# A change to a kernel

A Trainium2 kernel in raw Bass. Each change is traced through the code before it is run; then its result is given, and at the end why.

## The inputs

From the reference program:

~~~python
kernel_name = 'mk_prb_d1_jaxref_r8_b80a78'
~~~

The reference program's inputs, by name, type and shape:

~~~text
L0_attn_x: float32 [2, 2048, 128]
L0_attn_W_spin: float32 [128, 128]
L0_attn_b_spin: float32 [128]
L0_attn_W_global: float32 [128, 128]
L0_attn_W_J: float32 [128, 128]
L0_attn_beta: float32 [1]
L0_ffn_Wg: float32 [16, 128]
L0_ffn_bg: float32 [16]
L0_ffn_Wgu: float32 [16, 128, 256]
L0_ffn_bgu: float32 [16, 256]
L0_ffn_Wd: float32 [16, 128, 128]
L0_ffn_bd: float32 [16, 128]
~~~

## The kernel

This version passes the check below. Parts that the changes do not touch are left out, as marked.

~~~python
from contextlib import ExitStack
import concourse.bass as bass
from concourse import mybir
F32 = mybir.dt.float32
F32R = mybir.dt.float32r
BF16 = mybir.dt.bfloat16
U32 = mybir.dt.uint32
I32 = mybir.dt.int32
ALU = mybir.AluOpType
ACT = mybir.ActivationFunctionType
AX = mybir.AxisListType
P = 128
EPS = 1e-5
LIMIT = 7.0
ALPHA = 1.702
def build(nc, x, W_spin, b_spin, W_global, W_J, beta, Wg, bg, Wgu, bgu, Wd, bd, out):
    NB, N, D = x.shape
    NE, _, F2 = Wgu.shape
    F = F2 // 2
    assert D == P and F == P and N == 2048 and NB == 2 and NE == 16
    TB = N // P
    NT = NB * TB
    CB = TB // 4
    NCH = NT // 4
    NSB = NCH
    STEPS = NSB * TB
    NSLOT_TILES = 2 * NT + NE
    NG = NSLOT_TILES // 4
    WC = F2 + D
    AC = D + NE
    SCALE = 1.0 / float(D) ** 0.5
    BIG = 3.0e38
    LAG = 2
    RING = 4
    MOE_AT = 5 * TB - 4
    x_v = x.rearrange("b (p t) d -> b p t d", p=P)
    out_v = out.rearrange("b (p t) d -> b p t d", p=P)
    slots_x = nc.dram_tensor("slots_x", [NSLOT_TILES * P, D], F32, kind="Internal").ap()
    slots_y = nc.dram_tensor("slots_y", [NSLOT_TILES * P, D], F32, kind="Internal").ap()
    b_d = nc.dram_tensor("b_d", [NE, 2 * D], F32, kind="Internal").ap()
    b_slots = nc.dram_tensor("b_slots", [2, NSLOT_TILES * D], F32, kind="Internal").ap()
    eid_d = nc.dram_tensor("eid_d", [NSLOT_TILES, 1], I32, kind="Internal").ap()
    slots_x_v = slots_x.rearrange("(s p) d -> p s d", p=P)
    slots_y_v = slots_y.rearrange("(s p) d -> p s d", p=P)
    with ExitStack() as ctx:
        def sb(name, shape, dt=F32):
            return ctx.enter_context(nc.sbuf_tensor(name, shape, dt))
        def over(*groups):
            for group in groups[:-1]:
                with ExitStack() as turn:
                    yield [turn.enter_context(nc.sbuf_tensor(*t)) for t in group]
            yield [sb(*t) for t in groups[-1]]
        def sem(name):
            return ctx.enter_context(nc.semaphore(name))
# ... lines 55 to 64 left out
        sl = sb("sl", [P, NT, AC])
        field, logit = sl[:, :, 0:D], sl[:, :, D:AC]
        (w3_st,), (ph,) = over((("w3_st", [P, 4, P], F32),), (("ph", [P, RING, 512], F32R),))
        (wg_f,), (pl,) = over((("wg_f", [NE, P], F32),), (("pl", [P, RING, 512], F32R),))
        (_, w_f), (w2,) = over((("w_pad", [P, NE, WC], F32), ("w_f", [P, NE, WC], F32)), (("w2", [P, 2, NE, WC], F32R),))
        wh, wl = w2[:, 0], w2[:, 1]
        wb = sb("wb", [P, 2, 512], F32R)
        xs = sb("xs", [P, 2, 4, D])
        oT, oT_part = sb("oT", [P, 512]), sb("oT_part", [P, 512])
        b_rows = sb("b_rows", [NSLOT_TILES, 2, D], F32R)
# ... lines 75 to 85 left out
        AE = sb("AE", [P, NB, D + 2])
# ... lines 87 to 110 left out
        b_st = th[0:NE, 0:WC]
        ohb = xs[:, 1].rearrange("p a d -> p (a d)").bitcast(BF16)[:, 0:NT * NE]
        mean_bc = wglT
        wgu0 = late[:].rearrange("p (e n) -> p e n", e=NE)
        bufs = [late[:, 512 * k:512 * k + 512] for k in range(8)]
        KEY, OH1, OH2, TOT, INC, RANK = (w.rearrange("p (t e) -> p t e", t=NT) for w in bufs[0:6])
        MASK = bufs[6].rearrange("p (e t) -> p e t", e=NE)
# ... lines 118 to 120 left out
        def slot_hl(k):
            return tuple(w[:, k].rearrange("p (a b) -> p a b", a=4) for w in (ph, pl))
        slotT = [slot_hl(0), slot_hl(1)]
        gatedT = [slot_hl(2), slot_hl(3)]
        PS = ctx.enter_context(nc.psum_tensor("PS", [P, 8, 512], F32))
        S = PS[:, 0:3]
        E = PS[:, 3]
        MX = PS[:, 4:6]
        O = PS[:, 6:8]
        T = MX
        ld_x = [sem(f"ld_x{c}") for c in range(NCH)]
        ld_w, ld_g, ld_o = sem("ld_w"), sem("ld_g"), sem("ld_o")
        ld_b, ld_e, ld_e0 = sem("ld_b"), sem("ld_e"), sem("ld_e0")
# ... lines 134 to 147 left out
        mean_in, mean_ready, o_kept = sem("mean_in"), sem("mean_ready"), sem("o_kept")
        tanh_ready, part_kept = sem("tanh_ready"), sem("part_kept")
        wfold, w_row, w_hi, w_lo = sem("wfold"), sem("w_row"), sem("w_hi"), sem("w_lo")
        b_one, bd_hi, bd_lo, bd_kept = sem("b_one"), sem("bd_hi"), sem("bd_lo"), sem("bd_kept")
        b_found, b_kept, b_in = sem("b_found"), sem("b_kept"), [sem("b_in0"), sem("b_in1")]
        eid_kept, cols_in, wb_clear = sem("eid_kept"), sem("cols_in"), sem("wb_clear")
        dlt, exp_dlt, share = sem("dlt"), sem("exp_dlt"), sem("share")
        oh_ready, routed, eid_ready, route_done = sem("oh_ready"), sem("routed"), sem("eid_ready"), sem("route_done")
        scat = [[sem(f"scat0_{q}") for q in range(4)], [sem("scat1")]]
        weights_in, w_kept, ones_in = sem("weights_in"), sem("w_kept"), sem("ones_in")
        route_dve, route_pool = sem("route_dve"), sem("route_pool")
        xg_in = [sem("xg_in0"), sem("xg_in1")]
        y_out, y_sum = [sem(f"y_out{n}") for n in range(3)], sem("y_sum")
        t_fill, t_hi, t_lo = sem("t_fill"), sem("t_hi"), sem("t_lo")
        gu_done, y_done = sem("gu_done"), sem("y_done")
        gate_ready, up_ready, ga_ready = sem("gate_ready"), sem("up_ready"), sem("ga_ready")
        th_ready, au_ready, y_ready, y_last = sem("th_ready"), sem("au_ready"), sem("y_ready"), sem("y_last")
        gat = [sem(f"gat{k}") for k in range(NSB - 1)]
        gat_half = [sem("gat_half0"), sem("gat_half1")]
        x_added, both_added, fin_ready = sem("x_added"), sem("both_added"), sem("fin_ready")
        stored = [sem(f"stored{k}") for k in range(NSB)]
        TURN_AT = {1 + 2 * i: 4 + i for i in range(4)}
        SPIN_AT = {4 + h: [(1, h)] for h in range(8)}
        GLOBAL_AT = {12: 0, 14: 1}
        COUNT_AT = {16: 0, 17: 1}
        ROW_HI_AT = {32 + c: c for c in range(CB)}
        ROW_LO_AT = {44 + c: c for c in range(CB)}
        WEIGHT_HI_AT = {20 + 2 * n: n for n in range(NE)}
        WEIGHT_LO_AT = {**{28 + n: (n,) for n in range(4)}, **{40 + n: (n,) for n in range(4, 8)},
                        **{60 + n: (8 + 2 * n, 9 + 2 * n) for n in range(4)}}
        def field_at(i):
            k, r = divmod(i - 24, TB)
            return (k, r // 2) if k >= 0 and r in (0, 2) and k != 7 else None
        def query_at(i):
            if i in (4 * TB - 1, 4 * TB + 12):
                return 6 if i == 4 * TB - 1 else None
            return i // TB + 2 if i % TB == 12 and i // TB + 2 < NSB else None
        s_order = [("T", 0), ("T", 1), ("T", 2), ("G", 0), ("T", 3), ("G", 1)]
        e_order = [("S", 0, h) for h in range(8)]
# ... lines 187 to 202 left out
        e_no = {u: n for n, u in enumerate(e_order)}
        def e_at(use):
            return O[:, 1] if use[0] == "S" and use[2] % 2 else E
        def e_before(use):
            n = e_no[use]
            odd = [use[0] == "S" and use[2] % 2 for use in e_order[:n + 1]]
            return max([m + 1 for m in range(n) if odd[m] == odd[n]], default=0)
        def mx_no(k, q):
            return k * 17 + q
        def maxima_at(j):
            return range(-(-4 * j // 3), -(-4 * (j + 1) // 3)) if j < 12 else ()
        def rows_fill(g):
            return g if isinstance(g, int) and g < 3 else 2 * g - 3
        def gated_fill(g):
            return g + NG if isinstance(g, int) and g >= NG - 3 else 2 * g + 4
        def bc(ap, shape, at):
            return ap.unsqueeze(at).broadcast_to(shape)
        def tiles4(ap):
            return ap.rearrange("p (a b) -> p a b", a=4)
        block = ctx.enter_context(nc.Block())
        @block.sync
        def _(sp):
            with nc.allow_non_contiguous_dma(reason="small vectors"):
                def load_x(c):
                    b, t = c // CB, 4 * (c % CB)
                    sp.dma_start(xn[:, 4 * c:4 * c + 4], x_v[b][:, t:t + 4]).then_inc(ld_x[c], 16)
                load_x(0)
                sp.dma_start(w3_st[:, 0], W_spin).then_inc(ld_w, 16)
                sp.dma_start(spinT[:, 0:1], b_spin.unsqueeze(1)).then_inc(ld_w, 16)
                sp.dma_start(w3_st[:, 1], W_J).then_inc(ld_w, 16)
                load_x(1)
# ... lines 234 to 243 left out
                sp.dma_start(w_f[:, :, 0:F2], Wgu.rearrange("e k n -> k e n")).then_inc(ld_e, 16)
                sp.dma_start(wgu0, Wgu[:, 0].partition_broadcast(P)).then_inc(ld_e0, 16)
                sp.dma_start(w_f[:, :, F2:WC], Wd.rearrange("e k n -> k e n")).then_inc(ld_e, 16)
                sp.wait_ge(consts, 10)
                sp.dma_start(
                    slots_x.rearrange("(p r) d -> p (r d)", p=P).rearrange("p (a n) -> p a n", n=4 * D),
                    bc(xs[:, 0].rearrange("p a d -> p (a d)"), [P, NSLOT_TILES // 4, 4 * D], 1)).then_inc(zeroed, 16)
                sp.wait_ge(b_one, 1)
                sp.wait_ge(wfold, 4)
                sp.dma_start(w_f[0:1, :, 0:F2], b_st[:, 0:F2]).then_inc(w_row, 16)
                sp.wait_ge(bd_hi, 1)
                sp.wait_ge(bd_lo, 1)
                sp.dma_start(b_d.rearrange("e (s n) -> e s n", s=2), b_rows[0:NE].bitcast(F32)).then_inc(bd_kept, 16)
                def tokens_in(k):
                    if k >= 2:
                        sp.wait_ge(x_added, k - 1)
                    sp.dma_start(xs[:, k % 2], x_v[k // CB][:, 4 * (k % CB):4 * (k % CB) + 4]).then_inc(ld_x[k], 16)
                sp.wait_ge(zeroed, 16)
                tokens_in(0)
                sp.wait_ge(e_fill, e_no["R", 1] + 1)
                tokens_in(1)
                sp.wait_ge(eid_ready, 1)
                sp.dma_start(eid_d, eid[0:NSLOT_TILES]).then_inc(eid_kept, 16)
                sp.wait_ge(eid_kept, 16)
                sp.dma_start(cols_of[:], eid_d.rearrange("(o g a) z -> o g (a z)", o=1, a=4)).then_inc(cols_in, 16)
                tokens_in(2)
                tokens_in(3)
                sp.wait_ge(b_found, 16)
                sp.dma_start(b_slots.rearrange("s (t n) -> t s n", t=NSLOT_TILES), b_rows[:].bitcast(F32)).then_inc(b_kept, 16)
                def bias_in(g, u):
                    if g >= 2:
                        sp.wait_ge(y_done, 2 * g - 2)
                    sp.dma_start(wb[0:2, u].bitcast(F32), b_slots[:, 512 * g:512 * g + 512]).then_inc(b_in[u], 16)
                sp.wait_ge(b_kept, 16)
                sp.wait_ge(wb_clear, 1)
                bias_in(0, 0)
                bias_in(1, 1)
                tokens_in(4)
                for s in scat[0]:
                    sp.wait_ge(s, 16 * NT // 4)
                sp.wait_ge(scat[1][0], 16 * NT)
                sp.wait_ge(s_fill, s_no["X", CB * TB - 1] + 1)
                for u in range(2):
                    sp.dma_start(xy[:, u], slots_x_v[:, 4 * u:4 * u + 4]).then_inc(xg_in[u], 16)
                def rows_in(g, u):
                    sp.wait_ge(t_fill, rows_fill(g) + 1)
                    sp.dma_start(xy[:, u], slots_x_v[:, 4 * g + 8:4 * g + 12]).then_inc(xg_in[u], 16)
                def results_out(n):
                    if n == NG - 2:
                        sp.wait_ge(y_last, 2)
                    elif n == NG - 1:
                        sp.wait_ge(y_last, 3)
                        sp.wait_ge(y_sum, NG - 1)
                    else:
                        sp.wait_ge(y_sum, n + 1)
                    sp.dma_start(slots_y_v[:, 4 * n:4 * n + 4], yr[:, n % 3, :, 0:D]).then_inc(y_out[n % 3], 16)
                for g in range(4):
                    rows_in(g, g % 2)
                for g in range(2, NG):
                    if g + 4 < NG:
                        rows_in(g + 2, g % 2)
                    bias_in(g, g % 2)
                    if g >= 3:
                        results_out(g - 3)
                for n in range(NG - 3, NG):
                    results_out(n)
                tokens_in(5)
                tokens_in(6)
                for k in range(NSB):
                    if k == 4:
                        tokens_in(7)
                    for h in range(2 if k == NSB - 1 else 1):
                        t = 4 * (k % CB) + 2 * h
                        n = 2 if k == NSB - 1 else 4
                        sp.wait_ge(fin_ready, k + 1 + h)
                        sp.dma_start(out_v[k // CB][:, t:t + n], made[:, k % 4, 2 * h:2 * h + n]).then_inc(stored[k], 16)
                for k in range(NSB):
                    sp.wait_ge(stored[k], 32 if k == NSB - 1 else 16)
        @block.gpsimd
        def _(pool):
            g = nc.gpsimd
            g.memset(ident[:], 0.0).then_inc(consts, 1)
# ... lines 326 to 336 left out
            g.iota(iot[:], [[1, NSLOT_TILES]], base=0, channel_multiplier=0).then_inc(consts, 1)
            g.memset(xs[:, 0], 0.0).then_inc(consts, 1)
            g.memset(nmz[:], 0.0).then_inc(consts, 1)
            g.memset(AE[:, :, D:D + 2], 0.0).then_inc(consts, 1)
# ... lines 341 to 345 left out
            def rows_hi(c):
                g.tensor_copy(rows[c // CB][:, 0, 4 * (c % CB):4 * (c % CB) + 4], xn[:, 4 * c:4 * c + 4]).then_inc(row_h[c // CB], 1)
            def rows_lo(c):
                b, t = c // CB, 4 * (c % CB)
                g.tensor_tensor(rows[b][:, 1, t:t + 4], xn[:, 4 * c:4 * c + 4], rows[b][:, 0, t:t + 4].bitcast(F32),
                                ALU.subtract).then_inc(row_l[b], 1)
            def rows_of(c):
                rows_hi(c)
                pool.wait_ge(row_h[0], c + 1)
                rows_lo(c)
            def scales(c):
                n, q = c - CB, slice(4 * c, 4 * c + 4)
                pool.wait_ge(dev_in, c + 1)
                g.tensor_scalar(mv[:, q, 1], mv[:, q, 1], EPS, None, ALU.add).then_inc(var_up, 1)
                g.tensor_scalar(mv[:, q, 0], mv[:, q, 0], -1.0, None, ALU.mult).then_inc(var_up, 1)
                pool.wait_ge(var_up, 2 * n + 2)
                g.tensor_tensor(rstd[:, q], mv[:, q, 1], nhalf[:], ALU.pow).then_inc(root, 1)
                pool.wait_ge(root, n + 1)
                g.tensor_tensor(shift[:, q], mv[:, q, 0], rstd[:, q], ALU.mult).then_inc(scale_ready, 1)
# ... lines 365 to 372 left out
            def fold(k):
                q = slice(k * NE // 4, (k + 1) * NE // 4)
                g.tensor_tensor(w_f[:, q, 0:F2], w_f[:, q, 0:F2], wgu0[:, q], ALU.subtract).then_inc(wfold, 1)
# ... lines 376 to 380 left out
            for c in range(6, NCH):
                scales(c)
                if c >= 6:
                    pool.wait_ge(scale_ready, c - CB + 1)
                    for t in range(4 * c, 4 * c + 4):
                        ins = g.tensor_scalar(xn[:, t, 1:D], xn[:, t, 1:D], rstd[:, t:t + 1], shift[:, t:t + 1], ALU.mult, ALU.add)
                    ins.then_inc(xn_ready[c], 1)
            pool.wait_ge(xn_ready[NCH - 1], 1)
# ... lines 389 to 391 left out
            g.memset(MASK, 1.0).then_inc(route_consts, 1)
            g.tensor_scalar(rev, iot[:, 0:NE], -1.0, float(NE), ALU.mult, ALU.add).then_inc(route_consts, 1)
            g.tensor_scalar(j128, iot[:, 0:NT], float(P), None, ALU.mult).then_inc(route_consts, 1)
            pool.wait_ge(route_consts, 2)
# ... lines 396 to 398 left out
            for b in range(NB):
# ... lines 400 to 403 left out
                if b:
                    pool.wait_ge(exp_dlt, 1)
                    g.tensor_scalar(mk[:, 7], mk[:, 5], 1.0, None, ALU.add).then_inc(share, 1)
                pool.wait_ge(route_dve, 3 * b + 3)
                g.tensor_tensor(oh3[:, tb], OH1[:, tb], OH2[:, tb], ALU.add).then_inc(oh_ready, 1)
            pool.wait_ge(share, 2)
            g.tensor_tensor(w12[:, 1], w12[:, 0], mk[:, 5], ALU.mult).then_inc(share, 1)
            INC_E, TOT_E = (w.rearrange("p (e t) -> p e t", e=NE) for w in (bufs[4], bufs[3]))
# ... lines 412 to 414 left out
            pool.wait_ge(route_pool, 5)
            g.tensor_tensor(INC_E, INC_E, bc(small[:, 4], flat, 2), ALU.add).then_inc(route_pool, 1)
            pool.wait_ge(route_dve, 9)
            g.tensor_tensor(KEY, OH1, RANK, ALU.mult).then_inc(route_pool, 1)
# ... lines 419 to 421 left out
            for c in range(2):
# ... lines 423 to 432 left out
                for q in range(4):
                    if c:
                        pool.wait_ge(scat[0][q], 16 * NT // 4)
                    part = slice(q * NT // 4, (q + 1) * NT // 4)
                    g.tensor_copy(xn[:, part, 0], w12[:, c, part]).then_inc(weights_in, 1)
                    pool.wait_ge(weights_in, 4 * c + q + 1)
                    for t in range(part.start, part.stop):
                        pool.indirect_dma_start(slots_x, bass.IndirectOffsetOnAxis(ap=posu[:, c, t:t + 1], axis=0),
                                                xn[:, t], None).then_inc(scat[c][0 if c else q], 16)
            def weights_out(n):
                u = n % 2
                pool.wait_ge(xg_in[u], 16 * (n // 2 + 1))
                g.tensor_copy(w_slot[:, n], xy[:, u, :, 0]).then_inc(w_kept, 1)
                pool.wait_ge(w_kept, n + 1)
                g.memset(xy[:, u, :, 0], 1.0).then_inc(ones_in, 1)
            def results_sum(n):
                pool.wait_ge(y_ready, 2 * n + 2)
                g.tensor_tensor(yr[:, n % 3, :, 0:D], yr[:, n % 3, :, 0:D], yr[:, n % 3, :, D:2 * D], ALU.add).then_inc(y_sum, 1)
            weights_out(0)
            weights_out(1)
            for n in range(NG):
                u = n % 2
                if n + 2 < NG:
                    weights_out(n + 2)
                pool.wait_ge(up_ready, n + 1)
                pool.wait_ge(gate_ready, n + 1)
                g.tensor_tensor(gu_sb[:, u, 1], gu_sb[:, u, 1], gu_sb[:, u, 0], ALU.mult).then_inc(au_ready, 1)
                if n >= 3:
                    results_sum(n - 3)
            results_sum(NG - 3)
            pool.wait_ge(y_ready, 2 * NG - 3)
            h1 = yr[:, (NG - 1) % 3, 2:4]
            g.tensor_tensor(h1[:, :, 0:D], h1[:, :, 0:D], h1[:, :, D:2 * D], ALU.add).then_inc(y_sum, 1)
            for n in range(3):
                pool.wait_ge(y_out[n], 16 * len(range(n, NG, 3)))
            def gather(k, c, t, done):
                pool.indirect_dma_start((made[:, k % 4], gy[:, k % 2])[c][:, t], None, slots_y,
                                        bass.IndirectOffsetOnAxis(ap=posu[:, c, 4 * k + t:4 * k + t + 1], axis=0)
                                        ).then_inc(done, 16)
            for k in range(NSB - 1):
                for c in range(2):
                    if c and k >= 2:
                        pool.wait_ge(both_added, k - 1)
                    if c == 0 and k >= 4:
                        pool.wait_ge(stored[k - 4], 16)
                    for t in range(4):
                        gather(k, c, t, gat[k])
            pool.wait_ge(stored[NSB - 5], 16)
            pool.wait_ge(both_added, NSB - 2)
            for h in range(2):
                for c in range(2):
# ... lines 484 to 486 left out
        def _(pe):
            mm, turn = nc.tensor.matmul, nc.tensor.transpose
            def three(o, ah, al, bh, bl, start=True, stop=True):
                mm(o, ah, bh, start=start, stop=False)
                mm(o, ah, bl, start=False, stop=False)
                return mm(o, al, bh, start=False, stop=stop)
            def s_bank(*use):
                n = s_no[use]
                if n >= 3:
                    pe.wait_ge(s_lo, n - 2)
                return S[:, n % 3]
            def e_bank(*use):
                if e_before(use):
                    pe.wait_ge(e_free, e_before(use))
                return e_at(use)
            def mx_bank(k, q):
                n = mx_no(k, q)
                if n >= 2:
                    before, use = divmod(n - 2, 17)
                    if use == 16:
                        pe.wait_ge(cr_done, before + 1)
                    else:
                        pe.wait_ge(mx_free, 16 * before + use + 1)
                return MX[:, n % 2]
            pe.wait_ge(consts, 4)
            pe.wait_ge(folded, 2)
# ... lines 513 to 518 left out
            def turn_tokens(c):
                o = s_bank("T", c)
                pe.wait_ge(xn_ready[c], 1)
                for a in range(4):
                    m = turn(o[:, a * P:(a + 1) * P], xn[:, 4 * c + a], ident[:])
                m.then_inc(s_fill, 1)
            def queries(k):
                o = s_bank("G", k)
                b, c = k // CB, k % CB
                pe.wait_ge(s_lo, s_no["T", k] + 1)
                xh, xl = (xT[b][:, a, 512 * c:512 * c + 512] for a in range(2))
                three(o, Hh[:], Hl[:], xh, xl).then_inc(s_fill, 1)
            def maxima(k, q, a, c):
                o = mx_bank(k, q)
                if q == 0:
                    pe.wait_ge(s_hi, s_no["G", k] + 1)
                mm(o, gq[:, k % 3, 0, a * P:(a + 1) * P], xT[k // CB][:, 0, 512 * c:512 * c + 512],
                   start=True, stop=True).then_inc(mx_fill, 1)
            def shift_row(k):
                o = mx_bank(k, 16)
                pe.wait_ge(nmz_ready, k + 1)
                for a in range(4):
                    m = turn(o[:, a * P:(a + 1) * P], nmz[:, a], ident[:])
                m.then_inc(mx_fill, 1)
            def idle_products(n):
                for _ in range(n):
                    mm(O[:, 1, P:2 * P], ident[:], ident[:], start=True, stop=True)
# ... lines 546 to 557 left out
            def spins_and_logits(b, h):
                o = e_bank("S", b, h)
                pe.wait_ge(s_lo, s_no["T", CB * b + h // 2] + 1)
                for a in range(2):
                    t = 2 * h + a
                    tok = slice(t * P, (t + 1) * P)
                    m = three(o[:, a * AC:(a + 1) * AC], xT[b][:, 0, tok], xT[b][:, 1, tok], RGh[:], RGl[:])
                m.then_inc(e_fill, 1)
# ... lines 566 to 576 left out
            def turn_slots(u, bank, count):
                pe.wait_ge(ones_in, count)
                for a in range(4):
                    m = turn(T[:, bank, a * P:(a + 1) * P], xy[:, u, a], ident[:])
                m.then_inc(t_fill, 1)
            def score(i):
                k, j = divmod(i, TB)
                b = k // CB
                o = s_bank("X", i)
                if MOE_AT <= i < MOE_AT + 3:
                    pe.wait_ge(up_ready, NG if s_no["X", i] % 3 == 2 else NG - 1)
                if j == 0:
                    pe.wait_ge(cr_done, k + 1)
                    if b and k == CB:
                        pe.wait_ge(s_lo, s_no["T", NCH - 1] + 1)
                three(o, xT[b][:, 0, j * P:(j + 1) * P], xT[b][:, 1, j * P:(j + 1) * P],
                      gq[:, k % 3, 0], gq[:, k % 3, 1]).then_inc(s_fill, 1)
# ... lines 594 to 611 left out
            def global_row(b):
                o = e_bank("M", b)
                pe.wait_ge(mean_ready, b + 1)
                mm(o[:, 0:P], mean_bc[:], Cg[:], start=True, stop=True).then_inc(e_fill, 1)
            def count_pairs(k):
                o = e_bank("R", k)
                pe.wait_ge(oh_ready, 2)
                mm(o, (onesb, tri)[k][:], ohb, start=True, stop=True).then_inc(e_fill, 1)
# ... lines 620 to 632 left out
            def step(i):
                k, j = divmod(i, TB)
                if not MOE_AT <= i < MOE_AT + 4:
                    score(i)
                if i in TURN_AT:
                    turn_tokens(TURN_AT[i])
                if query_at(i):
                    queries(query_at(i))
                if k + 1 < NSB:
                    for q in maxima_at(j):
                        maxima(k + 1, q, q // 4, q % 4)
                    if j == 13:
                        shift_row(k + 1)
                if i >= LAG and not MOE_AT <= i < MOE_AT + LAG:
                    values(i - LAG)
                if i in (MOE_AT - 2, MOE_AT - 1):
                    pe.wait_ge(mx_free, 16 * (MOE_AT // TB + 1) + 15 + i % 2)
                    turn_slots(i % 2, 1 - i % 2, i % 2 + 1)
                for use in SPIN_AT.get(i, ()):
                    spins_and_logits(*use)
                if i in GLOBAL_AT:
                    global_row(GLOBAL_AT[i])
                if i in COUNT_AT:
                    count_pairs(COUNT_AT[i])
                if field_at(i):
                    fields(*field_at(i))
# ... lines 659 to 662 left out
            def experts_of(g):
                _, columns = nc.values_load_multi_w_load_instructions(
                    cols_of[:, g], engines=(mybir.EngineType.PE,), min_val=0, max_val=(NE - 1) * WC,
                    skip_runtime_bounds_check_because="the chip's own list of experts")
                return columns
            def gate_up(u, columns):
                xh, xl = slotT[u]
                for a, e in enumerate(columns):
                    cols = bass.ds(e, F2)
                    m = three(PS[:, 2 * u + a // 2, (a % 2) * F2:(a % 2 + 1) * F2], xh[:, a], xl[:, a], wh2[:, cols], wl2[:, cols])
                m.then_inc(gu_done, 1)
            def turn_gated(g, u, bank):
                pe.wait_ge(ga_ready, g + 1)
                for a in range(4):
                    m = turn(T[:, bank, a * P:(a + 1) * P], gu_sb[:, u, 1, a * P:(a + 1) * P], ident[:])
                m.then_inc(t_fill, 1)
# ... lines 679 to 695 left out
            def b_uses(g, u):
                return 8 * (g - u) + 16
# ... lines 698 to 742 left out
        def _(act):
            A = nc.scalar.activation
            def deviation(c):
                act.wait_ge(dev_in, c + 1)
                A(rstd[:, 4 * c:4 * c + 4], mv[:, 4 * c:4 * c + 4, 1], ACT.Sqrt, bias=epsc[:]).then_inc(dev_out, 1)
            def normalise(c, first=0, last=4):
                if c < CB:
                    act.wait_ge(rstd_ready, c + 1)
                else:
                    act.wait_ge(scale_ready, c - CB + 1)
                for t in range(4 * c + first, 4 * c + last):
                    ins = A(xn[:, t, 1:D], xn[:, t, 1:D], ACT.Identity, bias=shift[:, t:t + 1], scale=rstd[:, t:t + 1])
                if last == 4:
                    ins.then_inc(xn_ready[c], 1)
            def tokens_hi(c):
                n, b = s_no["T", c], c // CB
                act.wait_ge(s_fill, n + 1)
                A(xT[b][:, 0, 512 * (c % CB):512 * (c % CB) + 512], S[:, n % 3], ACT.Identity,
                  accum_out=xsum[:, b, c % CB:c % CB + 1]).then_inc(s_hi, 1)
            def queries_hi(k):
                n = s_no["G", k]
                act.wait_ge(s_fill, n + 1)
                A(gq[:, k % 3, 0], S[:, n % 3], ACT.Copy).then_inc(s_hi, 1)
            def spins_out(b, h):
                act.wait_ge(e_fill, e_no["S", b, h] + 1)
                t = b * TB + 2 * h
                A(sl[:, t:t + 2], e_at(("S", b, h))[:, 0:2 * AC].rearrange("p (a n) -> p a n", a=2), ACT.Copy).then_inc(e_free, 1)
# ... lines 770 to 807 left out
            def exponent(i):
                n = s_no["X", i]
                act.wait_ge(s_fill, n + 1)
                A(S[:, n % 3], S[:, n % 3], ACT.Exp).then_inc(exp_done, 1)
            def prob_hi(i):
                n = s_no["X", i]
                if i >= RING:
                    act.wait_ge(pv_done, i - RING + 1)
                if MOE_AT <= i < MOE_AT + 2:
                    act.wait_ge(gu_done, NG - 1 + i - MOE_AT)
                if MOE_AT + 2 <= i < MOE_AT + 4:
                    act.wait_ge(y_done, 2 * (NG - 3 + i - MOE_AT))
                act.wait_ge(exp_done, i + 1)
                A(ph[:, i % RING], S[:, n % 3], ACT.Copy).then_inc(s_hi, 1)
            def shift_in(k):
                n = mx_no(k, 16)
                act.wait_ge(mx_fill, n + 1)
                A(gq[0:1, k % 3, 0], MX[0:1, n % 2], ACT.Copy).then_inc(cr_done, 1)
            def values_hi(k):
                act.wait_ge(pv_done, TB * (k + 1))
                A(oT[:], O[:, k % 2], ACT.Copy).then_inc(o_kept, 1)
            def rows_hi(n, bank, g, u):
                if not (isinstance(g, int) and g < 2):
                    act.wait_ge(gu_done, g - 1)
                act.wait_ge(t_fill, n + 1)
                A(slotT[u][0], tiles4(T[:, bank]), ACT.Copy).then_inc(t_hi, 1)
            def mean_out(b):
                act.wait_ge(mean_in, b + 1)
                if b:
                    act.wait_ge(e_fill, e_no["M", b - 1] + 1)
                A(mean_bc[:], ident[:], ACT.Identity, bias=xsum[:, b, CB:CB + 1], scale=0.0).then_inc(mean_ready, 1)
            def squash(k):
                act.wait_ge(e_free, e_no["F", k, 1] + 1)
                if k == 0:
                    act.wait_ge(ld_o, 16)
                A(field[:, 4 * k:4 * k + 4], field[:, 4 * k:4 * k + 4], ACT.Tanh, scale=betac[:]).then_inc(tanh_ready, 1)
            def step(i):
                k, j = divmod(i, TB)
                if not MOE_AT <= i < MOE_AT + 3:
                    exponent(i)
                    prob_hi(i)
                if i in TURN_AT:
                    tokens_hi(TURN_AT[i])
                if query_at(i):
                    queries_hi(query_at(i))
                if j == 13 and k + 1 < NSB:
                    shift_in(k + 1)
                for use in SPIN_AT.get(i, ()):
                    spins_out(*use)
                if j == 2 and k:
                    values_hi(k - 1)
                if j == 12 and k:
                    squash(k - 1)
                if i in (MOE_AT - 2, MOE_AT - 1):
                    act.wait_ge(pv_done, i - 1)
                    rows_hi(i % 2, 1 - i % 2, i % 2, i % 2)
                if i in (9, 13):
                    mean_out(i // 4 - 2)
                if i == 16:
                    act.wait_ge(e_fill, e_no["R", 0] + 1)
                    act.wait_ge(route_dve, 6)
                    A(bufs[3].rearrange("p (e t) -> p e t", e=NE), E.rearrange("p (t e) -> p e t", t=NT),
                      ACT.Copy).then_inc(e_free, 1)
                if i == 14:
                    act.wait_ge(dlt, 1)
                    A(mk[:, 5], mk[:, 4], ACT.Exp).then_inc(exp_dlt, 1)
                if i in WEIGHT_HI_AT:
                    n = WEIGHT_HI_AT[i]
                    if n == 0:
                        act.wait_ge(w_row, 16)
                    A(wh[:, n], w_f[:, n], ACT.Copy).then_inc(w_hi, 1)
                if i in ROW_HI_AT:
                    c = ROW_HI_AT[i]
                    if c == 0:
                        act.wait_ge(route_done, 1)
                    A(rows[1][:, 0, 4 * c:4 * c + 4, 1:D], xn[:, TB + 4 * c:TB + 4 * c + 4, 1:D], ACT.Copy).then_inc(row_h[1], 1)
# ... lines 884 to 888 left out
            def gated_hi(n, bank, g, u):
                if not (isinstance(g, int) and g < 2):
                    act.wait_ge(y_done, 2 * g - 2)
                act.wait_ge(t_fill, n + 1)
                A(gatedT[u][0], tiles4(T[:, bank]), ACT.Copy).then_inc(t_hi, 1)
            def sigmoid_half(g, u):
                act.wait_ge(gate_ready, g + 1)
                if not (isinstance(g, int) and g == 0):
                    act.wait_ge(ga_ready, g)
                A(th[:], gu_sb[:, u, 0], ACT.Tanh, scale=ALPHA).then_inc(th_ready, 1)
            def y_copy(g):
                if g >= 3:
                    act.wait_ge(y_out[g % 3], 16 * (g // 3))
                for h in range(2):
                    act.wait_ge(y_done, 2 * g + h + 1)
                    for a in range(2):
                        ins = A(yr[:, g % 3, 2 * h + a], O[:, h, 2 * D * a:2 * D * a + 2 * D], ACT.Copy,
                                scale=w_slot[:, g, 2 * h + a:2 * h + a + 1])
                    ins.then_inc(y_ready, 1)
# ... lines 908 to 934 left out
            for h in range(2):
                act.wait_ge(e_free, e_no["F", 7, h] + 1)
                f = field[:, NT - 4 + 2 * h:NT - 2 + 2 * h]
                A(f, f, ACT.Tanh, scale=betac[:]).then_inc(tanh_ready, 1)
        @block.vector
        def _(dve):
            v = nc.vector
            count = [0]
            def link(ins):
                count[0] += 1
                ins.then_inc(dchain, 1)
                dve.wait_ge(dchain, count[0])
            def moments(c):
                dve.wait_ge(ld_x[c], 16)
                for t in range(4 * c, 4 * c + 4):
                    ins = v.bn_stats(stats[:, t], xn[:, t])
                link(ins)
                for t in range(4 * c, 4 * c + 4):
                    ins = v.bn_aggr(mv[:, t], stats[:, t])
                ins.then_inc(dev_in, 1)
                v.memset(xn[:, 4 * c:4 * c + 4, 0:1], 1.0)
            def inverse(c):
                dve.wait_ge(dev_out, c + 1)
                r = rstd[:, 4 * c:4 * c + 4]
                link(v.reciprocal(r, r))
                v.scalar_tensor_tensor(out=shift[:, 4 * c:4 * c + 4], in0=mv[:, 4 * c:4 * c + 4, 0], scalar=-1.0, in1=r,
                                       op0=ALU.mult, op1=ALU.mult).then_inc(rstd_ready, 1)
            def normalise(c):
                if c < CB:
                    dve.wait_ge(rstd_ready, c + 1)
                    for t in range(4 * c, 4 * c + 4):
                        ins = v.tensor_scalar(xn[:, t, 1:D], xn[:, t, 1:D], rstd[:, t:t + 1], shift[:, t:t + 1], ALU.mult, ALU.add)
                else:
                    dve.wait_ge(scale_ready, c - CB + 1)
                    for t in range(4 * c, 4 * c + 4):
                        ins = v.scalar_tensor_tensor(out=xn[:, t, 1:D], in0=xn[:, t, 1:D], scalar=rstd[:, t:t + 1],
                                                     in1=shift[:, t:t + 1].broadcast_to([P, D - 1]), op0=ALU.mult, op1=ALU.add)
                ins.then_inc(xn_ready[c], 1)
            def lo(use, dst, high):
                n = s_no[use]
                dve.wait_ge(s_hi, n + 1)
                v.tensor_tensor(dst, S[:, n % 3], high.bitcast(F32), ALU.subtract).then_inc(s_lo, 1)
            def tokens_lo(c):
                xh, xl = (xT[c // CB][:, a, 512 * (c % CB):512 * (c % CB) + 512] for a in range(2))
                lo(("T", c), xl, xh)
            def queries_lo(k):
                lo(("G", k), gq[:, k % 3, 1], gq[:, k % 3, 0])
            def prob_lo(i):
                lo(("X", i), pl[:, i % RING], ph[:, i % RING])
            def maximum(k, q, a, c):
                n = mx_no(k, q)
                dve.wait_ge(mx_fill, n + 1)
                v.tensor_reduce(mx4[:, a, c:c + 1], MX[:, n % 2], AX.X, ALU.max).then_inc(mx_free, 1)
            def shifts(k):
                dve.wait_ge(mx_free, 16 * k + 16)
                v.tensor_reduce(nmz[:, :, 0], mx4[:], AX.X, ALU.max, negate=True).then_inc(nmz_ready, 1)
            def mean_step(b):
                dve.wait_ge(s_hi, s_no["T", CB * b + CB - 1] + 1)
                v.tensor_reduce(xsum[:, b, CB:CB + 1], xsum[:, b, 0:CB], AX.X, ALU.add).then_inc(mean_in, 1)
            def global_in(b):
                dve.wait_ge(e_fill, e_no["M", b] + 1)
                dve.wait_ge(w_cut, 1)
                v.tensor_tensor(AE[0:1, b, 0:D], E[0:1, 0:P], brow[:], ALU.add).then_inc(e_free, 1)
            def combine(k, h):
                w = D + 2
                dve.wait_ge(e_fill, e_no["F", k, h] + 1)
                parts = (MX[:, 0] if (k, h) == (7, 1) else E)[:, 0:2 * w].rearrange("p (a n) -> p a n", a=2)
                link(v.reciprocal(rden[:, 2 * h:2 * h + 2], parts[:, :, D]))
                for a in range(2):
                    t = 4 * k + 2 * h + a
                    ins = v.scalar_tensor_tensor(out=field[:, t], in0=parts[:, a, 0:D], scalar=rden[:, 2 * h + a:2 * h + a + 1],
                                                 in1=field[:, t], op0=ALU.mult, op1=ALU.add)
                ins.then_inc(e_free, 1)
            moments(0)
# ... lines 1009 to 1045 left out
            up_bias = b_st[:, 0:F2].rearrange("p (f s) -> p f s", s=2)[:, :, 1]
            v.tensor_scalar(up_bias, up_bias, 1.0, None, ALU.add).then_inc(b_one, 1)
            by_expert = "p (e t) -> p e t"
            flat = [P, NE, NT]
            TOT_F, INC_F = bufs[3], bufs[4]
            TOT_E, INC_E, KEY_E = (w.rearrange(by_expert, e=NE) for w in (bufs[3], bufs[4], bufs[0]))
            full = [P, NT, NE]
            half = [P, TB, NE]
            def choose(b, piece):
# ... lines 1055 to 1061 left out
                elif piece == 1:
                    dve.wait_ge(route_pool, 2 * b + 1)
                    link(v.tensor_reduce(mk[:, 1, tb], key, AX.X, ALU.max))
                    link(v.tensor_tensor(oh1, key, bc(mk[:, 1, tb], half, 2), ALU.is_equal))
                    link(v.scalar_tensor_tensor(out=lg, in0=oh1, scalar=-BIG, in1=lg, op0=ALU.mult, op1=ALU.add))
                elif piece == 2:
                    link(v.tensor_reduce(mk[:, 2, tb], lg, AX.X, ALU.max))
# ... lines 1069 to 1075 left out
            def route(piece):
# ... lines 1077 to 1079 left out
                elif piece == 5:
                    dve.wait_ge(e_free, e_no["R", 0] + 1)
                    link(v.tensor_tensor_scan(INC_F, bufs[6], TOT_F, 0.0, ALU.mult, ALU.add))
                    v.tensor_copy(small[:, 0], INC_E[:, :, NT - 1]).then_inc(route_dve, 1)
                    dve.wait_ge(route_dve, 7)
                elif piece == 6:
                    link(v.tensor_scalar(tiles_i[:], small[:, 0], float(P - 1), None, ALU.add))
                    link(v.tensor_scalar(tiles_i[:], tiles_i[:], 7, None, ALU.arith_shift_right))
                    link(v.tensor_copy(small[:, 1], tiles_i[:]))
                elif piece == 7:
                    link(v.memset(small[:, 2], 1.0))
                    link(v.tensor_tensor_scan(ends[:], small[:, 2], small[:, 1], 0.0, ALU.mult, ALU.add))
                    link(v.tensor_tensor(small[:, 3], ends[:], small[:, 1], ALU.subtract))
                    v.tensor_scalar(small[:, 4], small[:, 3], float(P), None, ALU.mult).then_inc(route_dve, 1)
                elif piece == 8:
                    dve.wait_ge(e_fill, e_no["R", 1] + 1)
                    dve.wait_ge(route_pool, 6)
                    v.tensor_tensor(RANK, E.rearrange("p (t e) -> p t e", t=NT), INC_E.rearrange("p e t -> p t e"),
                                    ALU.add).then_inc(e_free, 1)
                    dve.wait_ge(e_free, e_no["R", 1] + 1)
                    v.tensor_copy(small[:, 0], small[:, 1]).then_inc(route_dve, 1)
                elif piece in (9, 10):
                    c = piece - 9
                    dve.wait_ge(route_pool, 7 + c)
                    link(v.tensor_reduce(mk[:, 6], (KEY, TOT)[c], AX.X, ALU.add))
                    v.tensor_copy(posu[:, c], mk[:, 6]).then_inc(routed, 1)
                    dve.wait_ge(routed, c + 1)
# ... lines 1107 to 1109 left out
                elif piece == 12:
                    link(v.tensor_reduce(count_of, small[0:NSLOT_TILES, 3, 0:NE - 1], AX.X, ALU.add))
                    v.tensor_copy(eid_u[0:NSLOT_TILES], count_of)
                    v.tensor_scalar(eid[0:NSLOT_TILES], count_of, float(WC), None, ALU.mult).then_inc(eid_ready, 1)
                    dve.wait_ge(eid_ready, 1)
                    v.tensor_copy(small[:, 0], small[:, 1]).then_inc(route_done, 1)
            CHOOSE_AT = {7: (0, 0), 9: (0, 1), 10: (0, 2), 11: (0, 3), 12: (1, 0), 13: (1, 1), 14: (1, 2), 15: (1, 3)}
            ROUTE_AT = {16: 4, 17: 5, 18: 6, 19: 7, 20: 8, 22: 9, 23: 10, 24: 11, 25: 12}
            def slot_lo(n, bank, pair):
                dve.wait_ge(t_hi, n + 1)
                v.tensor_tensor(pair[1], tiles4(T[:, bank]), pair[0].bitcast(F32), ALU.subtract).then_inc(t_lo, 1)
            def add_x(k):
                dve.wait_ge(ld_x[k], 32)
                dve.wait_ge(tanh_ready, k + 1)
                f = field[:, 4 * k:4 * k + 4]
                v.tensor_tensor(f, f, xs[:, k % 2], ALU.add).then_inc(x_added, 1)
            def add_both(k):
                dve.wait_ge(gat[k], 128)
                v.tensor_tensor(made[:, k % 4], made[:, k % 4], gy[:, k % 2], ALU.add).then_inc(both_added, 1)
            def finish(k):
                dve.wait_ge(both_added, k + 1)
                dve.wait_ge(x_added, k + 1)
                m = made[:, k % 4]
                v.tensor_tensor(m, m, field[:, 4 * k:4 * k + 4], ALU.add).then_inc(fin_ready, 1)
            ADD_X_AT = {40: 0, 54: 1, 66: 2, 78: 3, 94: 4, 110: 5, 126: 6}
            BOTH_AT = {MOE_AT + 11 + 6 * k: k for k in range(7)}
            FINISH_AT = {MOE_AT + 13 + 6 * k + 2 * (k == 6): k for k in range(7)}
            def step(i):
                k, j = divmod(i, TB)
                if i and not MOE_AT <= i < MOE_AT + 3:
                    prob_lo(i - 1)
                    if i == MOE_AT - 1:
                        slot_lo(0, 1, slotT[0])
                    if i - 1 in TURN_AT:
                        tokens_lo(TURN_AT[i - 1])
                    if query_at(i - 1):
                        queries_lo(query_at(i - 1))
                if k + 1 < NSB:
                    for q in maxima_at(j):
                        maximum(k + 1, q, q // 4, q % 4)
                    if j == 12:
                        shifts(k + 1)
                if field_at(i):
                    combine(*field_at(i))
                if i in (8, 10):
                    mean_step(i // 2 - 4)
                if i - 1 in GLOBAL_AT:
                    global_in(GLOBAL_AT[i - 1])
                if i in CHOOSE_AT:
                    choose(*CHOOSE_AT[i])
                if i in ROUTE_AT:
                    route(ROUTE_AT[i])
                if i in ROW_LO_AT:
                    c = ROW_LO_AT[i]
                    t = 4 * c
                    dve.wait_ge(row_h[1], c + 1)
                    v.tensor_tensor(rows[1][:, 1, t:t + 4, 1:D], xn[:, TB + t:TB + t + 4, 1:D],
                                    rows[1][:, 0, t:t + 4, 1:D].bitcast(F32), ALU.subtract).then_inc(row_l[1], 1)
                for n in WEIGHT_LO_AT.get(i, ()):
                    dve.wait_ge(w_hi, n + 1)
                    v.tensor_tensor(wl[:, n], w_f[:, n], wh[:, n].bitcast(F32), ALU.subtract).then_inc(w_lo, 1)
                if i in ADD_X_AT:
                    add_x(ADD_X_AT[i])
                if i in BOTH_AT:
                    add_both(BOTH_AT[i])
                if i in FINISH_AT:
                    finish(FINISH_AT[i])
# ... lines 1177 to 1183 left out
            def gate_up(g, u):
                dve.wait_ge(gu_done, g + 1)
                t3 = PS[:, 2 * u:2 * u + 2].rearrange("p b (a f s) -> p (b a) f s", a=2, s=2)
                gate, up = (gu_sb[:, u, s].rearrange("p (a f) -> p a f", a=4) for s in range(2))
                v.tensor_scalar(gate, t3[:, :, :, 0], LIMIT, 0.5, ALU.min, ALU.mult).then_inc(gate_ready, 1)
                v.tensor_scalar(up, t3[:, :, :, 1], 1.0 - LIMIT, 1.0 + LIMIT, ALU.max, ALU.min).then_inc(up_ready, 1)
            def gated(g, u):
                dve.wait_ge(th_ready, g + 1)
                dve.wait_ge(au_ready, g + 1)
                v.scalar_tensor_tensor(out=gu_sb[:, u, 1], in0=th[:], scalar=1.0, in1=gu_sb[:, u, 1],
                                       op0=ALU.add, op1=ALU.mult).then_inc(ga_ready, 1)
            def expert_step(g, u, rows=True):
                gate_up(g, u)
                if rows:
                    slot_lo(rows_fill(g + 2), 0, slotT[u])
                slot_lo(gated_fill(g - 1), 1, gatedT[1 - u])
                gated(g, u)
# ... lines 1201 to 1209 left out
            def y_copy(g, halves=2):
                dve.wait_ge(y_out[g % 3], 16 * (g // 3))
                for h in range(halves):
# ... lines 1213 to 1218 left out
                    for a in range(2):
                        y = yr[:, g % 3, t[a], 0:D]
                        ins = v.scalar_tensor_tensor(out=y, in0=parts[:, a, 1], scalar=w_slot[:, g, t[a]:t[a] + 1], in1=y,
                                                     op0=ALU.mult, op1=ALU.add)
                    ins.then_inc(y_last, 1)
            y_copy(NG - 2)
# ... lines 1225 to 1232 left out
            combine(7, 1)
            dve.wait_ge(ld_x[7], 32)
            m = made[:, 3]
            f = field[:, NT - 4:NT]
            for h in range(2):
                t = slice(2 * h, 2 * h + 2)
                dve.wait_ge(tanh_ready, NSB + h)
                link(v.tensor_tensor(f[:, t], f[:, t], xs[:, 1, t], ALU.add))
            for h in range(2):
                t = slice(2 * h, 2 * h + 2)
                dve.wait_ge(gat_half[h], 64)
                link(v.tensor_tensor(m[:, t], m[:, t], gy[:, 1, t], ALU.add))
                v.tensor_tensor(m[:, t], m[:, t], f[:, t], ALU.add).then_inc(fin_ready, 1)
_INS = ["L0_attn_x", "L0_attn_W_spin", "L0_attn_b_spin", "L0_attn_W_global", "L0_attn_W_J", "L0_attn_beta",
        "L0_ffn_Wg", "L0_ffn_bg", "L0_ffn_Wgu", "L0_ffn_bgu", "L0_ffn_Wd", "L0_ffn_bd"]
def kernel(**inputs):
# ... lines 1249 to 1254 left out
    for name in _INS:
        a = _np.ascontiguousarray(inputs[name])
        arrays[f"in_{name}"] = a
        args.append(nc.dram_tensor(f"in_{name}", a.shape, _mybir.dt.from_np(a.dtype), kind="ExternalInput").ap())
    shape = inputs["L0_attn_x"].shape
    args.append(nc.dram_tensor("out_y", shape, _mybir.dt.float32, kind="ExternalOutput").ap())
    build(nc, *args)
    r = _run(nc, [arrays], core_ids=[0])
    return r.results[0]["out_y"]
~~~

## The check

Each version is built for the chip and then run in the instruction-level simulator with its race detector on. The run must end, and the outputs must be finite and agree with the reference within bounds. A version can fail by a data race, a semaphore race, a deadlock, NaN or inf, wrong values, a read of memory that it has not written, or a refusal by the build. The simulator fills memory that was never written with NaN and refuses most reads of bytes that still belong to an earlier tile. The race detector takes semaphore waits and drains, with what follows from them, as order. Queue order serves between TensorE's matmuls and transposes, except in the row-tile case below; on another engine it does not order a compute instruction's write after an earlier compute instruction's read, whatever the distance. It also counts as data races, when nothing orders them, two engines on one PSUM bank and 32-partition quadrant, reads included; two matmuls from different row tiles of one tiling mode into one bank and quadrant; and two Pool instructions in which different Q7 cores both read or both write the same 16 partitions, the cores being counted from each operand's start partition. A wait on an engine's compute instruction covers its earlier compute instructions. Most reads of SBUF or PSUM bytes last written under another tensor's name are refused, padding included.

## Change 1, to the kernel above

~~~diff
--- before.py
+++ after.py
@@ -266,8 +266,6 @@
                 sp.dma_start(eid_d, eid[0:NSLOT_TILES]).then_inc(eid_kept, 16)
                 sp.wait_ge(eid_kept, 16)
                 sp.dma_start(cols_of[:], eid_d.rearrange("(o g a) z -> o g (a z)", o=1, a=4)).then_inc(cols_in, 16)
-                tokens_in(2)
-                tokens_in(3)
                 sp.wait_ge(b_found, 16)
                 sp.dma_start(b_slots.rearrange("s (t n) -> t s n", t=NSLOT_TILES), b_rows[:].bitcast(F32)).then_inc(b_kept, 16)
                 def bias_in(g, u):
@@ -278,7 +276,6 @@
                 sp.wait_ge(wb_clear, 1)
                 bias_in(0, 0)
                 bias_in(1, 1)
-                tokens_in(4)
                 for s in scat[0]:
                     sp.wait_ge(s, 16 * NT // 4)
                 sp.wait_ge(scat[1][0], 16 * NT)
@@ -299,6 +296,8 @@
                     sp.dma_start(slots_y_v[:, 4 * n:4 * n + 4], yr[:, n % 3, :, 0:D]).then_inc(y_out[n % 3], 16)
                 for g in range(4):
                     rows_in(g, g % 2)
+                tokens_in(2)
+                tokens_in(3)
                 for g in range(2, NG):
                     if g + 4 < NG:
                         rows_in(g + 2, g % 2)
@@ -307,6 +306,7 @@
                         results_out(g - 3)
                 for n in range(NG - 3, NG):
                     results_out(n)
+                tokens_in(4)
                 tokens_in(5)
                 tokens_in(6)
                 for k in range(NSB):
@@ -448,6 +448,13 @@
             def results_sum(n):
                 pool.wait_ge(y_ready, 2 * n + 2)
                 g.tensor_tensor(yr[:, n % 3, :, 0:D], yr[:, n % 3, :, 0:D], yr[:, n % 3, :, D:2 * D], ALU.add).then_inc(y_sum, 1)
+            def add_x(k):
+                pool.wait_ge(ld_x[k], 32)
+                pool.wait_ge(tanh_ready, k + 1)
+                f = field[:, 4 * k:4 * k + 4]
+                g.tensor_tensor(f, f, xs[:, k % 2], ALU.add).then_inc(x_added, 1)
+            add_x(0)
+            add_x(1)
             weights_out(0)
             weights_out(1)
             for n in range(NG):
@@ -463,6 +470,7 @@
             pool.wait_ge(y_ready, 2 * NG - 3)
             h1 = yr[:, (NG - 1) % 3, 2:4]
             g.tensor_tensor(h1[:, :, 0:D], h1[:, :, 0:D], h1[:, :, D:2 * D], ALU.add).then_inc(y_sum, 1)
+            add_x(2)
             for n in range(3):
                 pool.wait_ge(y_out[n], 16 * len(range(n, NG, 3)))
             def gather(k, c, t, done):
@@ -1131,7 +1139,7 @@
                 dve.wait_ge(x_added, k + 1)
                 m = made[:, k % 4]
                 v.tensor_tensor(m, m, field[:, 4 * k:4 * k + 4], ALU.add).then_inc(fin_ready, 1)
-            ADD_X_AT = {40: 0, 54: 1, 66: 2, 78: 3, 94: 4, 110: 5, 126: 6}
+            ADD_X_AT = {78: 3, 94: 4, 110: 5, 126: 6}
             BOTH_AT = {MOE_AT + 11 + 6 * k: k for k in range(7)}
             FINISH_AT = {MOE_AT + 13 + 6 * k + 2 * (k == 6): k for k in range(7)}
             def step(i):
~~~

### Trace

1. The diff, hunk by hunk.
 - SP loses `tokens_in(2)` and `tokens_in(3)` after `cols_in`, and `tokens_in(4)` after `bias_in(1, 1)`.
 - SP gains `tokens_in(2)` and `tokens_in(3)` after the first four `rows_in`, and `tokens_in(4)` after the last `results_out`. Touched: `xs[:, k % 2]`, `ld_x[k]`, `x_added`.
 - Pool gains `add_x` with calls 0 and 1 before `weights_out(0)`, and call 2 after the `h1` add. Touched: `field`, `xs`, `x_added`, `tanh_ready`.
 - DVE loses add_x 0, 1, 2 (steps 40, 54, 66) and keeps 3 to 6.

2. Operands of the new Pool add. `f` and `xs[:, k % 2]` are both fp32 in SBUF, `[128, 4, 128]`, with no PSUM operand, so the add is legal. Every operand starts at partition 0, so each Q7 core keeps its own 16 partitions.

3. Do the early Pool calls hang? `add_x(0)` needs `ld_x[0]` at 32: the initial load plus `tokens_in(0)`, which SP issues after `zeroed`. It also needs `tanh_ready` 1, from `squash(0)` at ACT step 28. `add_x(1)` needs `tokens_in(1)`, behind the "R",1 fill of step 17, and `squash(1)` at step 44. TB = 16, so MOE_AT = 76. Neither printed chain requires Pool's `weights_out`, so both calls can finish before the expert phase.

4. Does SP hang at its moved calls? `rows_in(0..3)` waits on `t_fill` 1, 2, 3, 4, since `rows_fill(3)` = 3. Then `tokens_in(2)` waits `x_added` 1 and `tokens_in(3)` waits 2, supplied by Pool calls placed before `weights_out(0)`. `t_fill` already depends on `ones_in`, which follows them. No cycle appears.

5. Are the reused halves safe for k = 2 and 3? `tokens_in(2)` overwrites `xs[:, 0]`, last read by `add_x(0)`, and `x_added` >= 1 follows. `tokens_in(3)` overwrites `xs[:, 1]` after `x_added` >= 2. Could DVE supply one of these counts? DVE's first remaining call, `add_x(3)`, needs `ld_x[3]` at 32, which follows `tokens_in(3)` itself. Counts 1 and 2 can therefore come only from Pool.

6. Can count 3 be met in two ways? `tokens_in(4)` does `sp.wait_ge(x_added, k - 1)`, hence >= 3. With two from Pool already in, the third could be Pool's `add_x(2)` or DVE's `add_x(3)`. The DVE call waits for `ld_x[3]` 32 and `tanh_ready` 4. `ld_x[3]` follows `tokens_in(3)`, which needed only count 2; `tanh_ready` comes from ACT. Neither mentions `add_x(2)`.

7. Does another printed chain put DVE step 78 after Pool's `add_x(2)`? NT = 32, NSLOT_TILES = 80, NG = 20. DVE `y_copy(18)` waits `y_out[0]` 96, whose last contributor is `results_out(15)`; that needs `y_sum` 16. A call for group 19 would wait `y_out[1]` 96, through `results_out(16)` and `y_sum` 17. `h1` is `y_sum` 19, and `add_x(2)` comes after it. The first gathers, behind `add_x(2)`, reach DVE at `add_both(0)`, step 87, later than step 78. Parts of `y_copy` and the DVE loop are left out, but the only semaphore incremented by `add_x(2)` is `x_added`, and the printed order supplies no edge.

8. Does SP itself order `tokens_in(4)` after `add_x(2)`? It comes after `results_out(19)`, which waits `y_sum` 19, the increment of `h1`. That instruction precedes `add_x(2)`, so it does not cover it. The remaining guard is `x_added` >= 3, which `add_x(3)` may satisfy.

9. Consequence. If DVE counts first, the DMA of tokens 4 writes `xs[:, 0]` while Pool's `add_x(2)` may still read it. The Trainium skill says engines run in parallel and synchronize only through semaphores, so nothing closes this. The two increments on two engines are unordered, and the wait cannot tell them apart.

10. Remaining waits. `tokens_in(5)` asks for 4, which on the early path can be met by 0, 1, 3 and `add_x(4)`. `finish(2)` asks for 3 and carries the same ambiguity in its count, though by then the gathers stand behind `add_x(2)`. No bytes are read unwritten, and no space changes.

11. Weighing: the build and the early phase should hold. The first fault expected is the `x_added` >= 3 wait of `tokens_in(4)`, which increments from two unordered engines can meet. The possible overwrite of `xs[:, 0]` follows from it, so a semaphore race is forecast ahead of the data race.

Verdict before the run: it fails with a semaphore race (chance of passing: 5 in 100).

### Result

The version failed with a semaphore race.

~~~text
SemaphoreRace: SP (I-220) waits for semaphore $221 x_added >= 3, which can be met by Pool (I-780) (incremented it to 3) and also by DVE (I-6850) (incremented it to 4): on hardware the wait may pass after either.
~~~

## Trying a fix

Steps 6 and 8 found this: SP I-220 is `tokens_in(4)`, Pool I-780 is `add_x(2)` and DVE I-6850 is `add_x(3)`. The repair can order the DVE increment after Pool's third; a wait in DVE `add_x` also settles the counts in `tokens_in(5)` and `finish(2)`.

~~~diff
--- before.py
+++ after.py
@@ -1129,4 +1129,5 @@
             def add_x(k):
                 dve.wait_ge(ld_x[k], 32)
+                dve.wait_ge(x_added, k)
                 dve.wait_ge(tanh_ready, k + 1)
                 f = field[:, 4 * k:4 * k + 4]
~~~

For k = 3, only Pool's three adds can meet the new wait, so DVE's increment follows every increment that `tokens_in(4)` counts. For k = 4 to 6 the wait names DVE's preceding add. The risk is a cycle through DVE step 78, but the message shows Pool reaching 3 before DVE reached 4, so Pool did not need that DVE add. A hidden race on another semaphore is the remaining, smaller risk. Chance of passing: 88 in 100.

The patched version passed the check.

The run confirms that the race is gone and that the wait deadlocks nothing; the patched version was not run on a chip. The patch cures the fault, and Pool keeps its three adds. It gives up an overlap: DVE's queue stands at step 78 until Pool's `add_x(2)`. Issuing `tokens_in(3)` after the last `results_out`, behind a wait for `x_added` 3, would give the same order through `ld_x[3]`.

## Why change 1 failed

Where increments from two unordered engines can each supply the count, a wait for it proves only that enough increments came, not whose they were. An increment it does not count is safe when ordered after the wait, or after the increments it counted.

In the original kernel every `add_x` incremented from DVE's one queue, so count 3 could only mean `add_x(2)`.

A chip could be harmed (not run): the Trainium skill's overview says engines synchronize only through semaphores, so an early DVE count could let the DMA overwrite `xs[:, 0]` under Pool's read.

The trace in hindsight. The forecast was right. Step 6 decided it, and steps 7 and 8 found no printed edge; step 7 named left-out parts of `y_copy`, and the message settles that doubt.

To carry over. When some of a loop's increments of one semaphore move to another engine, check every wait on it: could increments from two unordered engines supply the count it asks for, and does that count still stand for the buffer reuse it guards?
